# A change to a kernel

A Trainium2 kernel in raw Bass. Each change is traced through the code before it is run; then its result is given, and at the end why.

## The inputs

From the reference program:

~~~python
kernel_name = 'mk_xattn_ffn_d4_seqx_r8_6b7468'
~~~

The reference program's inputs, by name, type and shape:

~~~text
x: float32 [16, 256, 128]
ctx_1024: float32 [16, 64, 128]
mask_Bx1xSxS2_ik1: int32 [16, 1, 256, 64]
L0_xattn_Wq: float32 [128, 1024]
L0_xattn_Wk: float32 [128, 1024]
L0_xattn_Wv: float32 [128, 1024]
L0_xattn_Wo: float32 [1024, 128]
L0_xattn_bo: float32 [128]
L0_ffn_ln_g: float32 [128]
L0_ffn_ln_b: float32 [128]
L0_ffn_bn_g: float32 [128]
L0_ffn_bn_b: float32 [128]
L0_ffn_bn_mean: float32 [128]
L0_ffn_bn_var: float32 [128]
L0_ffn_Wr: float32 [128, 8]
L0_ffn_br: float32 [8]
L0_ffn_W_down: float32 [8, 128, 64]
L0_ffn_b_down: float32 [8, 64]
L0_ffn_W_up: float32 [8, 64, 128]
L0_ffn_b_up: float32 [8, 128]
L1_xattn_w_proj: float32 [128, 128]
L1_xattn_b_proj: float32 [128]
L1_ffn_gate_w: float32 [8, 128]
L1_ffn_gate_b: float32 [8]
L1_ffn_w1: float32 [8, 128, 176]
L1_ffn_b1: float32 [8, 176]
L1_ffn_w3: float32 [8, 128, 176]
L1_ffn_b3: float32 [8, 176]
L1_ffn_w2: float32 [8, 176, 128]
L1_ffn_b2: float32 [8, 128]
L1_ffn_sw1: float32 [128, 176]
L1_ffn_sb1: float32 [176]
L1_ffn_sw3: float32 [128, 176]
L1_ffn_sb3: float32 [176]
L1_ffn_sw2: float32 [176, 128]
L1_ffn_sb2: float32 [128]
L2_xattn_wq: float32 [128, 128]
L2_xattn_wk: float32 [128, 128]
L2_xattn_wv: float32 [128, 128]
L2_xattn_wo: float32 [128, 128]
L2_xattn_bo: float32 [128]
L2_ffn_sim_matrix: float32 [128, 16]
L2_ffn_gates: float32 [16]
L2_ffn_q_proj: float32 [16, 128, 128]
L2_ffn_k_proj: float32 [16, 128, 128]
L2_ffn_v_proj: float32 [16, 128, 128]
L2_ffn_o_proj: float32 [16, 128, 128]
L3_xattn_Wq: float32 [128, 128]
L3_xattn_bq: float32 [128]
L3_xattn_Wk: float32 [128, 128]
L3_xattn_bk: float32 [128]
L3_xattn_Wv: float32 [128, 128]
L3_xattn_bv: float32 [128]
L3_xattn_Wo: float32 [128, 128]
L3_xattn_bo: float32 [128]
L3_ffn_w_gate: float32 [384, 128]
L3_ffn_w_up: float32 [384, 128]
L3_ffn_w_down: float32 [128, 384]
~~~

## The kernel

This version passes the check below. Parts that the changes do not touch are left out, as marked.

~~~python
from contextlib import ExitStack
import concourse.bass as bass
from concourse import mybir
F32 = mybir.dt.float32
BF16 = mybir.dt.bfloat16
F32R = mybir.dt.float32r
I32 = mybir.dt.int32
ALU = mybir.AluOpType
ACT = mybir.ActivationFunctionType
AX = mybir.AxisListType
N_SUBLAYERS = 8
P = 128
B, S, SC = 16, 256, 64
TILES = B * S // P
TPI = 4
BPI = 2
ITERS = TILES // TPI
H = 16
PAIRS = H // 2
KEYS = H * SC
# ... lines 21 to 32 left out
        self.sem, self.base = sem, Signal.PRIME
    def at(self, n):
        return n + self.base
# ... lines 36 to 44 left out
class Program:
# ... lines 46 to 51 left out
    def end_block(self, counts):
        for name, n in counts.items():
            self.named[name].base += n
SIGNALS = [
    "ln_var", "ln_rstd", "ln_out", "ln_T", "xT_ready", "bias_added", "x_added",
    "ctx_ready", "kv_proj", "kv_ready", "khat_ready", "q_proj", "q_ready", "mask_ready",
    "scores", "shifted", "shifted_T", "probs", "heads_out", "heads_norm", "heads_T", "headsT_ready", "attn_proj",
    "dve_steps", "pool_steps", "act_steps", "ahead", "split", "up_scaled", "up_ready", "ctx_high", "ctx_split", "n_split", "q_split", "k_split", "khat_first", "x_split", "x_high", "x_loaded", "weights_qk", "inputs", "out_stored",
    "z_ready", "gate_logits", "gate_exp", "gate_ready", "gate_T", "gate_parts",
    "hidden", "hidden_b", "hidden_ready", "ffn_out", "ffn_outT", "ffn_outT_ready", "gate_bcast", "hidden_mul", "hidden_act",
# ... lines 62 to 68 stand in the diff
    for dst, src in pairs:
        eng.dma_start(dst, src).then_inc(signal.sem, 16)
def buffers(nc, ctx, tag):
    def sb(name, shape, dt=F32):
        return ctx.enter_context(nc.sbuf_tensor(f"{name}_{tag}", shape, dt))
    return sb
class Ahead:
# ... lines 76 to 82 left out
    def convert(self, pr, act):
        act.wait_ge(pr.sig("ahead").sem, pr.sig("ahead").at(16 * len(self.loads)))
        for dst, src in self.copies:
            pr.nc.scalar.activation(dst, src, ACT.Copy)
    def split(self, pr, pool):
        if self.splits:
            pool.wait_ge(pr.sig("ahead").sem, pr.sig("ahead").at(16 * len(self.loads)))
# ... lines 90 to 94 left out
    def counts(self):
        return dict(ahead=16 * len(self.loads), split=len(self.splits))
def ln_buffers(sb):
    return dict(stats=sb("stats", [P, TPI, 6]), mv=sb("mv", [P, 4, TPI]), mean=sb("mean", [P, TPI]),
                vareps=sb("vareps", [P, TPI]), rstd=sb("rstd", [P, TPI]))
LN_STEPS = 3
def layernorm_vector(pr, dve, steps, i, w, x4, xn):
    nc = pr.nc
    for c in range(TPI):
        ins = nc.vector.bn_stats(w["stats"][:, c, :], x4[:, c, :])
# ... lines 105 to 109 left out
    nc.vector.tensor_scalar(w["mean"][:], mv[:, 0, :], 0.5, None, ALU.mult)
    steps.done(nc.vector.scalar_tensor_tensor(mv[:, 3, :], mv[:, 1, :], 0.25, mv[:, 1, :], ALU.mult, ALU.mult))
    nc.vector.scalar_tensor_tensor(w["vareps"][:], mv[:, 2, :], 1.0 / P, mv[:, 3, :], ALU.mult, ALU.add)\
        .then_inc(pr.sig("ln_var").sem, 1)
def layernorm_apply(pr, dve, w, x4, xn):
    for c in range(TPI):
        ins = pr.nc.vector.tensor_scalar(xn[:, c, :], x4[:, c, :], w["mean"][:, c:c + 1], w["rstd"][:, c:c + 1],
                                         ALU.subtract, ALU.mult)
    return ins
def layernorm_pool(pr, pool, n, w):
    pool.wait_ge(pr.sig("ln_var").sem, pr.sig("ln_var").at(n))
    pr.nc.gpsimd.tensor_tensor(w["rstd"][:], w["vareps"][:], w["mhalf"][:, 0:TPI], ALU.pow).then_inc(pr.sig("ln_rstd").sem, 1)
# ... lines 122 to 126 left out
    return dict(stats=sb("stats", [P, TILES, 6]), mv=sb("mv", [P, 4, TILES]), mean=sb("mean", [P, TILES]),
                vareps=sb("vareps", [P, TILES]), rstd=sb("rstd", [P, TILES]), mhalf=sb("mhalf32", [P, TILES]))
def all_ln_vector(pr, dve, done, w, x_sb, k=1):
    nc, st, mv, z = pr.nc, w["stats"], w["mv"], pr.sig("stats_ready")
    for i in range(TILES):
        ins = nc.vector.bn_stats(st[:, i, :], x_sb[:, i, :])
# ... lines 133 to 137 left out
    nc.vector.tensor_scalar(w["mean"][:], mv[:, 0, :], 0.5, None, ALU.mult)
    done(nc.vector.scalar_tensor_tensor(mv[:, 3, :], mv[:, 1, :], 0.25, mv[:, 1, :], ALU.mult, ALU.mult))
    nc.vector.scalar_tensor_tensor(w["vareps"][:], mv[:, 2, :], 1.0 / P, mv[:, 3, :], ALU.mult, ALU.add)\
        .then_inc(pr.sig("ln_var").sem, 1)
# ... lines 142 to 149 left out
    pool.wait_ge(pr.sig("ln_var").sem, pr.sig("ln_var").at(k))
    for part in range(RSTD_PARTS):
        c = slice(part * RSTD_TILES, (part + 1) * RSTD_TILES)
        pr.nc.gpsimd.tensor_tensor(w["rstd"][:, c], w["vareps"][:, c], w["mhalf"][:, c], ALU.pow)\
            .then_inc(pr.sig("ln_rstd").sem, 1)
def wait_rstd(pr, dve, n, k=1):
    if n % RSTD_TILES == 0:
        dve.wait_ge(pr.sig("ln_rstd").sem, pr.sig("ln_rstd").at((k - 1) * RSTD_PARTS + n // RSTD_TILES + 1))
N_INPUTS = 16 * 5
def wide_attention(pr, x_sb, common, wt, ahead):
    nc, s = pr.nc, pr.sig
    T4 = TPI * P
    with ExitStack() as ctx:
        def sb(name, shape, dt=F32):
            return ctx.enter_context(nc.sbuf_tensor(f"{name}_a0", shape, dt))
        ident, ctxT = common["ident"], common["ctxT"]
        wqT, wkT, wvT, wo, bo = (wt[k] for k in ("wqT", "wkT", "wvT", "wo", "bo"))
# ... lines 167 to 172 left out
        xn, xT = sb("xn", [P, TPI, P]), sb("xT", [P, 2, T4])
# ... lines 174 to 178 left out
        psT = ctx.enter_context(nc.psum_tensor("psT_a0", [P, KEYS], F32))
# ... lines 180 to 226 left out
                pool.wait_ge(s("ln_out").sem, s("ln_out").at(j + 1))
# ... lines 228 to 252 left out
                    act.wait_ge(s("scores").sem, s("scores").at((j - 1) * TPI))
                    ins = nc.scalar.activation(xT[:, q, :], bank, ACT.Copy)
                elif kind == "k":
                    act.wait_ge(s("scores").sem, s("scores").at((j - 1) * TPI))
# ... lines 257 to 268 left out
                nc.scalar.activation(e[:, g % 4, :], e[:, g % 4, :], ACT.Exp, scale=float(SC) ** -0.5).then_inc(s("probs").sem, 1)
# ... lines 270 to 290 left out
        def _(pe):
# ... lines 292 to 305 left out
                    pe.wait_ge(s("ln_out").sem, s("ln_out").at(j + 1))
# ... lines 307 to 318 left out
            def scores(n, g):
                c, p = g % TPI, g // TPI % 2
                pe.wait_ge(s("shifted").sem, s("shifted").at(n - 1))
                for h in range(2):
                    ins = nc.tensor.matmul(psS[g % 2][:, h * 512:(h + 1) * 512], xT[:, p, c * P:(c + 1) * P],
                                           khat[:, p, c // 2, 8 * h:8 * h + 8, :], start=True, stop=True)
                ins.then_inc(s("scores").sem, 1)
# ... lines 326 to 333 left out
                pe.wait_ge(s("x_added").sem, s("x_added").at(n))
# ... lines 335 to 367 left out
        def _(dve):
# ... lines 369 to 378 left out
                ins.then_inc(s("ln_out").sem, 1)
            def largest(n, g):
                dve.wait_ge(s("scores").sem, s("scores").at(n + 1))
                nc.vector.tensor_reduce(smax[:, g % 2, :], by_head(psS[g % 2][:]), axis=AX.X, op=ALU.max)\
                    .then_inc(s("maxed").sem, 1)
# ... lines 384 to 390 left out
                dve.wait_ge(s("probs").sem, s("probs").at(n + 1))
# ... lines 392 to 400 left out
            def add(n):
                dve.wait_ge(s("attn_proj").sem, s("attn_proj").at(n + 1))
                xc = x_sb[:, bass.ds(n, 1), :].rearrange("p a d -> p (a d)")
                nc.vector.tensor_tensor(xc, xc, psC[:, 0:P], ALU.add).then_inc(s("x_added").sem, 1)
# ... lines 405 to 419 left out
            dve.wait_ge(s("ln_rstd").sem, s("ln_rstd").at(1))
            normalised_x(0, 0)
            for par in range(2):
                dve.wait_ge(s("q_ready").sem, s("q_ready").at(3 + par))
                nc.vector.tensor_tensor(nl[:, par::2, :], psS[par][:].rearrange("p (h d) -> p h d", h=PAIRS), nh[:, par::2, :],
                                        ALU.subtract).then_inc(s("n_split").sem, 1)
# ... lines 426 to 431 left out
            dve.wait_ge(s("ln_rstd").sem, s("ln_rstd").at(RSTD_PARTS))
            run_bodies(dve, step)
            add(TILES - 1)
    n4, n1 = ITERS * TPI, ITERS
    pr.end_block(dict(**ahead.counts, x_loaded=16, weights_qk=32, inputs=N_INPUTS, ln_var=1, ln_rstd=RSTD_PARTS, stats_ready=1, pool_steps=1, dve_steps=2, ctx_ready=n1, ctx_high=n1, ctx_split=n1, n_split=2, ln_out=n1,
                      bias_added=n1, front_out=PER_ITER * n1, front_ready=PER_ITER * n1, q_proj=4, q_ready=4, scores=n4, maxed=n4,
                      shifted=n4, probs=n4, summed=n4, sums_inverted=n4, normed=n4, probs_T=n4, pT_ready=n4, attn_proj=n4,
                      x_added=n4))
# ... lines 440 to 445 left out
GROUPS = 4
GF = P // GROUPS
GK = 4 * SC
ST = BPI * P
MAXROW = 3 * GF
def narrow_attention(pr, x_sb, common, dram, layer, wt, ahead):
    nc, s = pr.nc, pr.sig
    masked = layer == 2
    dv = P // H
    T4 = TPI * P
    with ExitStack() as ctx:
        def sb(name, shape, dt=F32):
            return ctx.enter_context(nc.sbuf_tensor(f"{name}_a{layer}", shape, dt))
        w = dict(common)
        ident, ctxT, sel, ones = common["ident"], common["ctxT"], common["sel"], common["ones32"]
        ws, cols, bo = (wt[f"{k}{layer}"] for k in ("ws", "cols", "bo"))
        wq, wk, wv, wo = (ws[:, k, :] for k in range(4))
# ... lines 463 to 466 left out
        ks = sb("ks", [P, 2, BPI, GROUPS, GK], F32R)
        xs = sb("xs", [P, 2, GROUPS, T4], F32R)
        qh, ql = sb("qh", [P, T4], F32R), sb("ql", [P, T4], F32R)
        vs = sb("vs", [P, 2, BPI, PAIRS, GF])
        xn, xT = sb("xn", [P, TPI, P]), sb("xT", [P, T4])
        mP = sb("mP", [P, 2, 2, P])
        probs = sb("probs", [P, 2, GROUPS, 2, ST])
        heads = sb("heads", [P, 2, ST])
# ... lines 475 to 477 left out
        psV = ctx.enter_context(nc.psum_tensor(f"psV_a{layer}", [P, T4], F32))
        psT = ctx.enter_context(nc.psum_tensor(f"psT_a{layer}", [P, T4], F32))
        psF = ctx.enter_context(nc.psum_tensor(f"psF_a{layer}", [P, T4], F32))
        psP = ctx.enter_context(nc.psum_tensor(f"psP_a{layer}", [P, T4], F32))
        block = ctx.enter_context(nc.Block())
        @block.sync
        def _(sp):
            sp.dma_start(probs[MAXROW:P, 0, :, 0, :], dram["kmax"]).then_inc(s("kmax").sem, 16)
            def load_mask(j):
                sp.wait_ge(s("mask_ready").sem, s("mask_ready").at(j))
                sp.dma_start(maskf[:, 0, :], dram["mask"][:, j, :]).then_inc(s("wraw").sem, 16)
                sp.dma_start(maskf[:, 1, :], dram["maskT"][:, j, :]).then_inc(s("wraw").sem, 16)
            def stack(j):
# ... lines 491 to 504 stand in the diff
                stack(j)
                if not j:
                    ahead.start(pr, sp)
                if masked and j + 1 < ITERS:
                    load_mask(j + 1)
        @block.gpsimd
        def _(pool):
            nc.gpsimd.memset(mP[:], 0.0).then_inc(s("mP_zeroed").sem, 1)
            nc.gpsimd.memset(vs[:], 0.0).then_inc(s("v_zeroed").sem, 1)
            def add_bias(j):
                pool.wait_ge(s("ln_out").sem, s("ln_out").at(j + 1))
                if layer == 3 and not j:
                    pool.wait_ge(s("bv_ready").sem, s("bv_ready").at(2))
# ... lines 518 to 525 stand in the diff
        def _(act):
            def keys_high(k):
                act.wait_ge(s("k_proj").sem, s("k_proj").at(k + 1))
                nc.scalar.activation(kh[:, k * T4:(k + 1) * T4], psY[k][:], ACT.Identity, bias=cols[:, 1:2])\
                    .then_inc(s("k_high").sem, 1)
            def front_x(j):
                act.wait_ge(s("ln_T").sem, s("ln_T").at(j + 1))
                nc.scalar.activation(xT[:], psF[:], ACT.Copy).then_inc(s("xT_ready").sem, 1)
# ... lines 534 to 540 stand in the diff
                if j >= 2:
                    act.wait_ge(s("heads_out").sem, s("heads_out").at(2 * (j - 1)))
                for b in range(BPI):
                    v = psF[:, b * P:(b + 1) * P].rearrange("p (g e a d) -> p g e a d", e=2, a=2, d=dv)
                    for e in range(2):
                        for a in range(2):
                            r, col = slice(a * SC, (a + 1) * SC), e * 2 * dv + a * dv
                            ins = nc.scalar.activation(vs[r, j % 2, b, e::2, col:col + dv], v[r, :, e, a, :], ACT.Copy)
                ins.then_inc(s("v_ready").sem, 1)
            def front_k(j, heads_of):
                act.wait_ge(s("k_spread").sem, s("k_spread").at(j + 1))
                if j >= 2:
                    act.wait_ge(s("scores_T").sem, s("scores_T").at(8 * (j - 1)))
                src = psP[0:MAXROW, :].rearrange("p (g b k) -> p b g k", g=GROUPS, b=BPI)
                for h in heads_of:
                    ins = nc.scalar.activation(ks[0:MAXROW, j % 2, :, :, h * SC:(h + 1) * SC], src, ACT.Copy,
                                               scale=common["rowmask"][0:MAXROW, h:h + 1])
                    ins.then_inc(s("k_ready").sem, 1)
            def max_rows(b):
# ... lines 560 to 566 stand in the diff
                if b >= 2:
                    act.wait_ge(s("heads_out").sem, s("heads_out").at(b - 1))
                nc.scalar.activation(probs[:, b % 2, g, :, :], psX[g % 2][:].rearrange("p (e t) -> p e t", e=2), ACT.Exp,
# ... lines 570 to 580 stand in the diff
            front_x(0)
            front_q(0)
# ... lines 583 to 588 stand in the diff
            for b in range(B):
# ... lines 590 to 607 stand in the diff
        @block.tensor
        def _(pe):
            ctx3 = ctxT[:].rearrange("p (b k) -> p b k", b=B)
            def keys(k):
                nc.tensor.matmul(psY[k][:], wk, ctx3[:, 8 * k:8 * k + 8, 0:SC], start=True, stop=True).then_inc(s("k_proj").sem, 1)
            def front_x(j):
                pe.wait_ge(s("ln_out").sem, s("ln_out").at(j + 1))
                for c in range(TPI):
                    ins = nc.tensor.transpose(psF[:, c * P:(c + 1) * P], xn[:, c, :], ident[:])
                ins.then_inc(s("ln_T").sem, 1)
            def front_q(j):
                pe.wait_ge(s("xT_ready").sem, s("xT_ready").at(j + 1))
                nc.tensor.matmul(psF[:], wq, xT[:], start=True, stop=True).then_inc(s("q_proj").sem, 1)
            def front_v(j):
                for b in range(BPI):
                    ins = nc.tensor.matmul(psF[:, b * P:(b + 1) * P], ctx3[:, 2 * j + b, :], wv, start=True, stop=True)
                ins.then_inc(s("v_proj").sem, 1)
            def front_k(j):
                for g in range(GROUPS):
                    for m, part in enumerate((kh, kl)):
                        ins = nc.tensor.matmul(psP[:, g * P:(g + 1) * P], sel[:, 4 * m + g, :], part[:, j * P:(j + 1) * P],
                                               start=m == 0, stop=m == 1)
                ins.then_inc(s("k_spread").sem, 1)
            def scores(b, h):
                j, p, c = b // 2, b % 2, h // 2
                n = 4 * b + h
                pe.wait_ge(s("maxed").sem, s("maxed").at(max(0, n - 1)))
                if masked:
                    nc.tensor.matmul(psY[h % 2][:], common["identb"][:],
                                     maskb[:, j % 2, 0, (2 * p + c) * SC:(2 * p + c + 1) * SC].unsqueeze(1).broadcast_to([P, 8, SC]),
                                     start=True, stop=False)
                for e in range(2):
                    g = 2 * (h % 2) + e
                    t = p * ST + c * P
# ... lines 642 to 659 stand in the diff
                pe.wait_ge(s("max_ready").sem, s("max_ready").at(b + 1))
                pe.wait_ge(s("probs").sem, s("probs").at(max(0, 4 * b + g - 1)))
                if masked:
                    nc.tensor.matmul(psX[g % 2][:], common["dup"][:, p, :],
                                     maskb[:, j % 2, 1, :].unsqueeze(1).broadcast_to([P, 2, ST]), start=True, stop=False)
                for e in range(2):
# ... lines 666 to 688 stand in the diff
            if layer == 3:
                pe.wait_ge(s("bv_ready").sem, s("bv_ready").at(1))
                nc.tensor.matmul(psP[:, 0:P], xT[:, 0:P], wo, start=True, stop=True).then_inc(s("bv_proj").sem, 1)
            front_x(0)
            front_q(0)
            pe.wait_ge(s("k_split").sem, s("k_split").at(2))
            if layer == 3:
                pe.wait_ge(s("bv_ready").sem, s("bv_ready").at(2))
# ... lines 697 to 762 stand in the diff
                dve.wait_ge(s("wraw").sem, s("wraw").at((j + 1) * 32))
                if j >= 2:
                    dve.wait_ge(s("scores_T").sem, s("scores_T").at(8 * (j - 1)))
                nc.vector.tensor_scalar(maskb[:, j % 2, :, :], maskf[:], 0.0, NEG, ALU.is_equal, ALU.mult)\
                    .then_inc(s("mask_ready").sem, 1)
            def front_xn(j):
                dve.wait_ge(s("ln_rstd").sem, s("ln_rstd").at(j + 1))
                dve.wait_ge(s("ln_T").sem, s("ln_T").at(j))
                layernorm_apply(pr, dve, w, tile4(x_sb, j), xn).then_inc(s("ln_out").sem, 1)
            def keys_low(k):
                dve.wait_ge(s("k_high").sem, s("k_high").at(k + 1))
                c = slice(k * T4, (k + 1) * T4)
                nc.vector.scalar_tensor_tensor(kl[:, c], psY[k][:], cols[:, 1:2], kh[:, c], ALU.add, ALU.subtract)\
                    .then_inc(s("k_split").sem, 1)
# ... lines 777 to 783 stand in the diff
                dve.wait_ge(s("scores").sem, s("scores").at(4 * b + h + 1))
                if b >= 2:
                    dve.wait_ge(s("max_T").sem, s("max_T").at(b - 1))
                col = MAXROW + 8 * (h % 2)
                nc.vector.tensor_reduce(mP[:, b % 2, h // 2, col:col + 8], psY[h % 2][:].rearrange("p (h k) -> p h k", h=8),
                                        axis=AX.X, op=ALU.max).then_inc(s("maxed").sem, 1)
            def normalise(b):
                dve.wait_ge(s("heads_out").sem, s("heads_out").at(b + 1))
                if b >= 2:
                    dve.wait_ge(s("attn_proj").sem, s("attn_proj").at(b - 1))
                nc.vector.reciprocal(heads[:, b % 2, :], psV[:, ST:2 * ST]).then_inc(s("sums_inverted").sem, 1)
                dve.wait_ge(s("sums_inverted").sem, s("sums_inverted").at(b + 1))
                nc.vector.tensor_tensor(heads[:, b % 2, :], psV[:, 0:ST], heads[:, b % 2, :], ALU.mult)\
                    .then_inc(s("heads_norm").sem, 1)
            def add(b):
# ... lines 799 to 805 stand in the diff
            front_xn(0)
            if layer == 3:
                dve.wait_ge(s("bv_proj").sem, s("bv_proj").at(1))
                nc.vector.tensor_tensor(bo[:], bo[:], psP[:, 0:P], ALU.add).then_inc(s("bv_ready").sem, 1)
            front_q(0)
# ... lines 811 to 847 stand in the diff
    if masked:
        counts.update(mask_ready=n1, wraw=32 * n1)
    if layer == 3:
        counts.update(bv_ready=2, bv_proj=1)
    pr.end_block(counts)
def first_max(nc, steps, src, onehot, top, scratch, desc):
    shape = list(src.shape)
    steps.done(nc.vector.tensor_reduce(top, src, axis=AX.X, op=ALU.max))
    steps.done(nc.vector.tensor_tensor(scratch, src, top.unsqueeze(2).broadcast_to(shape), ALU.is_equal))
    steps.done(nc.vector.tensor_tensor(scratch, scratch, desc.unsqueeze(1).broadcast_to(shape), ALU.mult))
    steps.done(nc.vector.tensor_reduce(top, scratch, axis=AX.X, op=ALU.max))
    steps.done(nc.vector.tensor_tensor(onehot, desc.unsqueeze(1).broadcast_to(shape), top.unsqueeze(2).broadcast_to(shape),
# ... lines 860 to 867 left out
def layer0_ffn_weights(nc, ctx, dram):
    sb = buffers(nc, ctx, "f0w")
    E, CH = 8, 4
# ... lines 871 to 875 left out
def layer0_ffn(pr, x_sb, common, wt):
    nc, s = pr.nc, pr.sig
    E, CH = 8, 4
    T4 = TPI * P
    with ExitStack() as ctx:
        def sb(name, shape, dt=F32):
            return ctx.enter_context(nc.sbuf_tensor(f"{name}_f0", shape, dt))
        ident = common["ident"]
        wd, wu, wr, br, bup, cols, desc = (wt[k] for k in ("wd", "wu", "wr", "br", "bup", "cols", "desc"))
        bn = sb("bn", [P, 4])
        xn, zT = sb("xn", [P, TILES, P]), sb("zT", [P, TILES * P])
# ... lines 887 to 890 left out
        gd, gb, ones = sb("gd", [E, B]), sb("gb", [E, B, P]), sb("ones8", [E, P])
# ... lines 892 to 895 left out
        psT = [ctx.enter_context(nc.psum_tensor(f"psT{c}_f0", [P, T4], F32)) for c in range(2)]
# ... lines 897 to 906 left out
        def _(act):
            nc.scalar.activation(bn[:, 0:1], cols[:, 0:1], ACT.Copy, bias=EPS).then_inc(s("act_steps").sem, 1)
            for i in range(ITERS):
                act.wait_ge(s("ln_T").sem, s("ln_T").at(i + 1))
# ... lines 911 to 931 left out
                pe.wait_ge(s("ln_out").sem, s("ln_out").at(i + 1))
# ... lines 933 to 935 left out
                ins.then_inc(s("ln_T").sem, 1)
# ... lines 937 to 948 left out
                pe.wait_ge(s("x_added").sem, s("x_added").at(b - 1))
# ... lines 950 to 970 left out
                ins = nc.vector.tensor_scalar(xn[:, n, :], x_sb[:, n, :], w["mean"][:, n:n + 1], w["rstd"][:, n:n + 1],
                                              ALU.subtract, ALU.mult)
# ... lines 973 to 981 left out
                ins = nc.vector.tensor_scalar(xn[:, n, :], xn[:, n, :], w["mean"][:, n:n + 1], w["rstd"][:, n:n + 1],
                                              ALU.subtract, ALU.mult)
                if n % TPI == TPI - 1:
                    ins.then_inc(s("ln_out").sem, 1)
# ... lines 986 to 1018 left out
                        .then_inc(s("x_added").sem, 1)
    pr.end_block(dict(act_steps=1, pool_steps=2, dve_steps=NST, ln_var=2, ln_rstd=2 * RSTD_PARTS, stats_ready=2,
                      ln_out=ITERS, ln_T=ITERS, z_ready=ITERS, scaled=1, gate_logits=2, gate_exp=1, gate_ready=1,
                      hidden=B, hidden_ready=B, ffn_out=B, x_added=B))
def layer1_ffn_weights(nc, ctx, dram):
    sb = buffers(nc, ctx, "f1w")
    E, NE, CH = L1_E, L1_E + 1, L1_CH
# ... lines 1026 to 1035 left out
def layer1_ffn(pr, x_sb, common, wt):
    nc, s = pr.nc, pr.sig
    E, NE, CH = L1_E, L1_E + 1, L1_CH
    T4 = TPI * P
    with ExitStack() as ctx:
        def sb(name, shape, dt=F32):
            return ctx.enter_context(nc.sbuf_tensor(f"{name}_f1", shape, dt))
        w = dict(common)
        ident = common["ident"]
        w1h, w1l, w3h, w3l, w2, cols, gw, gb, desc, b2, selb = (wt[k] for k in ("w1h", "w1l", "w3h", "w3l", "w2", "cols", "gw", "gb", "desc", "b2", "selb"))
        xn, xT = sb("xn", [P, TPI, P]), sb("xT", [P, 2, T4])
# ... lines 1047 to 1076 left out
        def _(act):
            def front_x(j, q):
                act.wait_ge(s("ln_T").sem, s("ln_T").at(j + 1))
                nc.scalar.activation(xh[:, q, :], psM[:], ACT.Copy)
                nc.scalar.activation(xT[:, q, :], psM[:], ACT.Copy).then_inc(s("xT_ready").sem, 1)
# ... lines 1082 to 1125 left out
        def _(pe):
            pe.wait_ge(s("pool_steps").sem, s("pool_steps").at(2))
            def front_x(j):
                pe.wait_ge(s("ln_out").sem, s("ln_out").at(j + 1))
                for c in range(TPI):
                    ins = nc.tensor.transpose(psM[:, c * P:(c + 1) * P], xn[:, c, :], ident[:])
                ins.then_inc(s("ln_T").sem, 1)
# ... lines 1133 to 1190 left out
                                pe.wait_ge(s("x_added").sem, s("x_added").at(j * TPI))
# ... lines 1192 to 1205 left out
            pe.wait_ge(s("x_added").sem, s("x_added").at((ITERS - 1) * TPI))
            out_T(ITERS - 1)
        @block.vector
        def _(dve):
# ... lines 1210 to 1215 left out
            def front_ln(j):
                steps = front_steps(j, 0)
                layernorm_vector(pr, dve, steps, j, w, tile4(x_sb, j), xn)
                return steps
            def front_xn(j):
                dve.wait_ge(s("ln_rstd").sem, s("ln_rstd").at(j + 1))
                layernorm_apply(pr, dve, w, tile4(x_sb, j), xn).then_inc(s("ln_out").sem, 1)
# ... lines 1223 to 1259 left out
            def add(j):
                dve.wait_ge(s("ffn_outT_ready").sem, s("ffn_outT_ready").at(j + 1))
                x4 = tile4(x_sb, j)
                nc.vector.tensor_tensor(x4, x4, psM[:].rearrange("p (c d) -> p c d", d=P), ALU.add)\
                    .then_inc(s("x_added").sem, TPI)
# ... lines 1265 to 1303 left out
    n1, n4 = ITERS, ITERS * TPI
    pr.end_block(dict(pool_steps=2, x_split=n1, dve_steps=NST * n1, ln_var=n1, ln_rstd=n1, ln_out=n1, ln_T=n1, xT_ready=n1,
                      gate_logits=2 * n1, gate_exp=n1, gate_ready=n1, gate_T=n1, gate_parts=n1, hidden=n1 * CH, hidden_b=n1 * CH,
                      hidden_mul=n1 * CH, hidden_act=n1 * CH, hidden_ready=n1 * CH, gate_bcast=n1 * CH, ffn_out=n1, ffn_outT=n1,
                      ffn_outT_ready=n1, x_added=n4))
def layer2_ffn_weights(nc, ctx, dram):
    sb = buffers(nc, ctx, "f2w")
    E = L2_E
# ... lines 1312 to 1323 left out
def layer2_ffn(pr, x_sb, common, wt):
    nc, s = pr.nc, pr.sig
    E = L2_E
    T4 = TPI * P
    with ExitStack() as ctx:
        def sb(name, shape, dt=F32):
            return ctx.enter_context(nc.sbuf_tensor(f"{name}_f2", shape, dt))
        w = dict(common)
        ident = common["ident"]
        wq, wk, wv, wo, sim, ones, sg, tri, desc, selb = (wt[k] for k in ("wq", "wk", "wv", "wo", "sim", "ones", "sg", "tri",
# ... lines 1334 to 1337 left out
        xn, xT = sb("xn", [P, TPI, P]), sb("xT", [P, 2, T4])
# ... lines 1339 to 1344 left out
        RING = 4
        xs = sb("xs", [P, RING, T4])
# ... lines 1347 to 1405 left out
        def _(act):
# ... lines 1407 to 1409 left out
                act.wait_ge(s("ln_out").sem, s("ln_out").at(j + 1))
# ... lines 1411 to 1413 left out
            def front_x(j, q):
                act.wait_ge(s("ln_T").sem, s("ln_T").at(j + 1))
                nc.scalar.activation(xT[:, q, :], psM[:], ACT.Copy).then_inc(s("xT_ready").sem, 1)
# ... lines 1417 to 1447 left out
                                         accum_out=rs[:, c:c + 1]).then_inc(s("probs").sem, 1)
                act.wait_ge(s("vT").sem, s("vT").at(j + 1))
                nc.scalar.activation(v[:].rearrange("p c d -> p (c d)"), psM[:], ACT.Copy).then_inc(s("v_ready").sem, 1)
# ... lines 1451 to 1468 left out
        def _(pe):
# ... lines 1470 to 1473 left out
            def front_x(j):
                pe.wait_ge(s("ln_out").sem, s("ln_out").at(j + 1))
                for c in range(TPI):
                    ins = nc.tensor.transpose(psM[:, c * P:(c + 1) * P], xn[:, c, :], ident[:])
                ins.then_inc(s("ln_T").sem, 1)
# ... lines 1479 to 1502 left out
            def scores(j):
                pe.wait_ge(s("qkv_ready").sem, s("qkv_ready").at(2 * j + 2))
                for c in range(TPI):
                    t, b = c % 2, c // 2
                    nk = P * (t + 1)
                    nc.tensor.matmul(psA[c][:, 0:nk], qkvT[:, 0, c * P:(c + 1) * P], qkvT[:, 1, b * S:b * S + nk], start=True, stop=False)
                    nc.tensor.matmul(psA[c][:, t * P:nk], common["identb"][:], tri[:], start=False, stop=True).then_inc(s("scores").sem, 1)
# ... lines 1510 to 1515 left out
                pe.wait_ge(s("v_ready").sem, s("v_ready").at(j + 1))
# ... lines 1517 to 1568 left out
                                pe.wait_ge(s("x_added").sem, s("x_added").at((j - 1) * TPI))
                            front_parts(j + 1)
                if is_last(j):
                    pe.wait_ge(s("x_added").sem, s("x_added").at((j - 1) * TPI))
# ... lines 1573 to 1588 left out
            pe.wait_ge(s("x_added").sem, s("x_added").at((ITERS - 1) * TPI))
            out_T(ITERS - 1)
        @block.vector
        def _(dve):
# ... lines 1593 to 1602 left out
            def front_ln(j):
                steps = Steps(dve, s("dve_steps"), j, NST)
                steps.k = 2
                layernorm_vector(pr, dve, steps, j, w, tile4(x_sb, j), xn)
# ... lines 1607 to 1610 left out
            def front_xn(j):
                dve.wait_ge(s("ln_rstd").sem, s("ln_rstd").at(j + 1))
                dve.wait_ge(s("ln_T").sem, s("ln_T").at(j))
                layernorm_apply(pr, dve, w, tile4(x_sb, j), xn).then_inc(s("ln_out").sem, 1)
# ... lines 1615 to 1659 left out
                    dve.wait_ge(s("scores").sem, s("scores").at(j * TPI + c + 1))
# ... lines 1661 to 1669 left out
            def add(j):
                dve.wait_ge(s("ffn_outT_ready").sem, s("ffn_outT_ready").at(j + 1))
                x4 = tile4(x_sb, j)
                nc.vector.tensor_tensor(x4, x4, psM[:].rearrange("p (c d) -> p c d", d=P), ALU.add)\
                    .then_inc(s("x_added").sem, TPI)
# ... lines 1675 to 1728 left out
    n1, n4 = ITERS, ITERS * TPI
    pr.end_block(dict(x_high=(E - 1) * n1, x_split=(E - 1) * n1, pool_steps=2 + n1, act_steps=2, dve_steps=2 + NST * n1, ln_var=n1, ln_rstd=n1, ln_out=n1,
                      ln_T=n1, xT_ready=n1, gate_logits=n1 + 1, gate_ready=n1 + 2, gate_exp=2 * n1, gate_T=n1, gate_parts=n1,
# ... lines 1732 to 1746 left out
def layer3_ffn(pr, x_sb, common, wt):
# ... lines 1748 to 1752 left out
    with ExitStack() as ctx:
        def sb(name, shape, dt=F32):
            return ctx.enter_context(nc.sbuf_tensor(f"{name}_f3", shape, dt))
        ident = common["ident"]
# ... lines 1757 to 1768 left out
        mean, rstd = w["mean"], w["rstd"]
# ... lines 1770 to 1773 left out
        def part(t, r):
# ... lines 1775 to 1789 left out
        with nc.Block() as block:
# ... lines 1791 to 1817 left out
            def _(dve):
# ... lines 1819 to 1830 left out
                def largest(i):
                    dve.wait_ge(s("ln_out").sem, s("ln_out").at(i + 1))
                    nc.vector.tensor_reduce(am[:, X, i:i + 1], xq[:, i % 2, 0, :], axis=AX.X, op=ALU.max,
                                            apply_absolute_value=True).then_inc(s("maxed").sem, 1)
# ... lines 1835 to 1851 left out
        with nc.Block() as block:
# ... lines 1853 to 1858 left out
            def _(pe):
                def project(i, k):
                    pe.wait_ge(s("quant").sem, s("quant").at(i + 1))
                    for n in range(NP):
                        pe.wait_ge(s("hidden_b").sem, s("hidden_b").at((i - 1) * NP + n + 1))
                        nc.tensor.matmul(PS[n][:], wT[:, n // NI, (n % NI) * P:(n % NI + 1) * P], xq[:, k, 0, :],
                                         start=True, stop=True).then_inc(s("hidden").sem, 1)
# ... lines 1866 to 1876 left out
            def _(dve):
# ... lines 1878 to 1883 left out
                def largest(i):
                    for k, kept in ((G, gt), (U, up)):
                        dve.wait_ge(s("hidden_b").sem, s("hidden_b").at(i * NP + (NI if k == G else NP)))
                        nc.vector.tensor_reduce(am[:, k, bass.ds(i, 1)], kept[:, :, bass.ds(i, 1), :].rearrange("p n a t -> p (n a) t"),
                                                axis=AX.XY, op=ALU.max, apply_absolute_value=True).then_inc(s("maxed").sem, 1)
# ... lines 1889 to 2010 left out
                def add(i, k):
                    dve.wait_ge(s("ffn_out").sem, s("ffn_out").at(i + 1))
                    x4 = tile4(x_sb, i)
                    nc.vector.scalar_tensor_tensor(x4, PS[k][:].rearrange("p (c d) -> p c d", d=P), scale[:, O:O + 1], x4,
                                                   ALU.mult, ALU.add).then_inc(s("x_added").sem, 1)
# ... lines 2016 to 2024 left out
def build(nc, dram, out):
    with ExitStack() as ctx:
# ... lines 2027 to 2029 left out
        x_sb = ctx.enter_context(nc.sbuf_tensor("x_sb", [P, TILES, P], F32))
        common = {}
        def csb(name, shape, dt=F32):
            common[name] = ctx.enter_context(nc.sbuf_tensor(name, shape, dt))
# ... lines 2034 to 2082 left out
def laid_out(inp):
# ... lines 2084 to 2096 left out
    kmax = np.zeros((GF, GROUPS, 4, SC), np.float32)
# ... lines 2098 to 2171 left out
~~~

## The check

Each version is built for the chip and then run in the instruction-level simulator with its race detector on. The run must end, and the outputs must be finite and agree with the reference within bounds. A version can fail by a data race, a semaphore race, a deadlock, NaN or inf, wrong values, a read of memory that it has not written, or a refusal by the build. The simulator fills memory that was never written with NaN and refuses most reads of bytes that still belong to an earlier tile. The race detector takes semaphore waits and drains, with what follows from them, as order. Queue order serves between TensorE's matmuls and transposes, except in the row-tile case below; on another engine it does not order a compute instruction's write after an earlier compute instruction's read, whatever the distance. It also counts as data races, when nothing orders them, two engines on one PSUM bank and 32-partition quadrant, reads included; two matmuls from different row tiles of one tiling mode into one bank and quadrant; and two Pool instructions in which different Q7 cores both read or both write the same 16 partitions, the cores being counted from each operand's start partition. A wait on an engine's compute instruction covers its earlier compute instructions. Most reads of SBUF or PSUM bytes last written under another tensor's name are refused, padding included.

## Change 1, to the kernel above

~~~diff
--- before.py
+++ after.py
@@ -62,7 +62,7 @@
     "scaled", "qkv", "qkv_ready", "vT", "v_ready", "maxed", "pT", "pT_ready", "ao", "ao_ready",
     "absmax", "gmax", "quant", "wraw", "routes_kept", "sums_inverted",
     "front_out", "front_ready", "stats_ready", "probs_T", "normed", "summed",
-    "k_proj", "k_high", "kmax", "kmax_ready", "stacked_low", "stacked", "mP_zeroed", "v_zeroed", "v_proj", "k_spread", "k_ready", "max_T", "max_ready",
+    "k_proj", "k_high", "kmax", "kmax_ready", "stacked", "mP_zeroed", "v_zeroed", "v_proj", "k_spread", "k_ready", "max_T", "max_ready",
     "scores_T", "bv_ready", "bv_proj",
 ]
 def load(eng, signal, pairs):
@@ -491,14 +491,11 @@
                 if j >= 2:
                     sp.wait_ge(s("scores_T").sem, s("scores_T").at(8 * (j - 1)))
                 sp.wait_ge(s("q_ready").sem, s("q_ready").at(j + 1))
-                for r in range(2):
-                    for g in range(GROUPS):
-                        sp.dma_start(xs[GF * r:GF * r + GF, j % 2, g, :].bitcast(F32), qh[GF * g:GF * g + GF, :].bitcast(F32))\
-                            .then_inc(s("stacked").sem, 16)
                 sp.wait_ge(s("q_split").sem, s("q_split").at(j + 1))
                 for g in range(GROUPS):
-                    sp.dma_start(xs[2 * GF:3 * GF, j % 2, g, :].bitcast(F32), ql[GF * g:GF * g + GF, :].bitcast(F32))\
-                        .then_inc(s("stacked_low").sem, 16)
+                    for r, part in enumerate((qh, qh, ql)):
+                        sp.dma_start(xs[GF * r:GF * r + GF, j % 2, g, :].bitcast(F32), part[GF * g:GF * g + GF, :].bitcast(F32))\
+                            .then_inc(s("stacked").sem, 16)
             if masked:
                 load_mask(0)
             for j in range(ITERS):
@@ -518,8 +515,17 @@
                 x4 = tile4(x_sb, j)
                 nc.gpsimd.tensor_tensor(x4, x4, bo[:].unsqueeze(1).broadcast_to([P, TPI, P]), ALU.add)\
                     .then_inc(s("bias_added").sem, 1)
+            def front_xn(j):
+                pool.wait_ge(s("ln_rstd").sem, s("ln_rstd").at(j + 1))
+                pool.wait_ge(s("ln_T").sem, s("ln_T").at(j))
+                for c in range(TPI):
+                    ins = nc.gpsimd.tensor_scalar(xn[:, c, :], x_sb[:, j * TPI + c, :], w["mean"][:, c:c + 1], w["rstd"][:, c:c + 1],
+                                                  ALU.subtract, ALU.mult)
+                ins.then_inc(s("ln_out").sem, 1)
             for j in range(ITERS):
                 layernorm_pool(pr, pool, j + 1, w)
+                if j:
+                    front_xn(j)
                 add_bias(j)
             ahead.split(pr, pool)
         @block.scalar
@@ -534,7 +540,7 @@
             def front_q(j):
                 act.wait_ge(s("q_proj").sem, s("q_proj").at(j + 1))
                 if j:
-                    act.wait_ge(s("stacked").sem, s("stacked").at(128 * j))
+                    act.wait_ge(s("stacked").sem, s("stacked").at(192 * j))
                 nc.scalar.activation(qh[:], psF[:], ACT.Identity, bias=cols[:, 0:1]).then_inc(s("q_ready").sem, 1)
             def front_v(j):
                 act.wait_ge(s("v_proj").sem, s("v_proj").at(j + 1))
@@ -560,7 +566,7 @@
                 act.wait_ge(s("max_T").sem, s("max_T").at(b + 1))
                 j, p = b // 2, b % 2
                 nc.scalar.activation(xs[MAXROW:P, j % 2, :, p * ST:(p + 1) * ST],
-                                     psT[MAXROW:P, 0:ST].unsqueeze(1).broadcast_to([P - MAXROW, GROUPS, ST]), ACT.Copy)\
+                                     psT[MAXROW:P, ST:2 * ST].unsqueeze(1).broadcast_to([P - MAXROW, GROUPS, ST]), ACT.Copy)\
                     .then_inc(s("max_ready").sem, 1)
             def exp(b, g):
                 act.wait_ge(s("scores_T").sem, s("scores_T").at(4 * b + g + 1))
@@ -570,11 +576,6 @@
                                      scale=float(dv) ** -0.5).then_inc(s("probs").sem, 1)
             for k in range(2):
                 keys_high(k)
-            act.wait_ge(s("kmax").sem, s("kmax").at(16))
-            for q in range(2):
-                for b in range(BPI):
-                    nc.scalar.activation(ks[MAXROW:P, q, b, :, :], probs[MAXROW:P, 0, :, 0, :], ACT.Copy)\
-                       .then_inc(s("kmax_ready").sem, 1)
             if layer == 3:
                 nc.scalar.activation(xT[:, 0:P], ident[:], ACT.Identity, bias=cols[:, 2:3], scale=0.0).then_inc(s("bv_ready").sem, 1)
                 act.wait_ge(s("bv_proj").sem, s("bv_proj").at(1))
@@ -583,6 +584,11 @@
             act.wait_ge(s("v_zeroed").sem, s("v_zeroed").at(1))
             front_k(0, range(4))
             front_v(0)
+            act.wait_ge(s("kmax").sem, s("kmax").at(16))
+            for q in range(2):
+                for b in range(BPI):
+                    nc.scalar.activation(ks[MAXROW:P, q, b, :, :], probs[MAXROW:P, 0, :, 0, :], ACT.Copy)\
+                        .then_inc(s("kmax_ready").sem, 1)
             front_x(1)
             max_rows(0)
             front_q(1)
@@ -590,18 +596,18 @@
                 j, p = b // 2, b % 2
                 exp(b, 0)
                 exp(b, 1)
+                if not p and j + 2 < ITERS:
+                    front_x(j + 2)
                 if not p and j + 1 < ITERS:
-                    front_k(j + 1, range(2))
+                    front_k(j + 1, range(1))
                 if p and j + 2 < ITERS:
                     front_q(j + 2)
                 exp(b, 2)
-                if not p and j + 1 < ITERS:
-                    front_k(j + 1, range(2, 4))
                 exp(b, 3)
                 if b + 1 < B:
                     max_rows(b + 1)
-                if not p and j + 2 < ITERS:
-                    front_x(j + 2)
+                if not p and j + 1 < ITERS:
+                    front_k(j + 1, range(1, 4))
                 if p and j + 1 < ITERS:
                     front_v(j + 1)
             ahead.convert(pr, act)
@@ -642,18 +648,18 @@
                     ins = nc.tensor.matmul(psY[h % 2][:, e * GK:(e + 1) * GK], xs[0:MAXROW, j % 2, g, t:t + P],
                                            ks[0:MAXROW, j % 2, p, g, :], start=not masked, stop=not masked or e == 1)
                 ins.then_inc(s("scores").sem, 1)
-            def stacks(j):
-                pe.wait_ge(s("stacked").sem, s("stacked").at(128 * (j + 1)))
-                pe.wait_ge(s("stacked_low").sem, s("stacked_low").at(64 * (j + 1)))
+            def stacks(j, half):
+                pe.wait_ge(s("stacked").sem, s("stacked").at(192 * j + 96 * (half + 1)))
                 pe.wait_ge(s("k_ready").sem, s("k_ready").at(4 * j + 4))
                 if masked:
                     pe.wait_ge(s("mask_ready").sem, s("mask_ready").at(j + 1))
             def max_T(b):
                 pe.wait_ge(s("maxed").sem, s("maxed").at(4 * b + 4))
+                pe.wait_ge(s("x_added").sem, s("x_added").at(max(0, b - 2)))
                 if b:
                     pe.wait_ge(s("max_ready").sem, s("max_ready").at(b))
                 for c in range(2):
-                    ins = nc.tensor.transpose(psT[:, c * P:(c + 1) * P], mP[:, b % 2, c, :], ident[:])
+                    ins = nc.tensor.transpose(psT[:, ST + c * P:ST + (c + 1) * P], mP[:, b % 2, c, :], ident[:])
                 ins.then_inc(s("max_T").sem, 1)
             def scores_T(b, g):
                 j, p = b // 2, b % 2
@@ -666,23 +672,24 @@
                     ins = nc.tensor.matmul(psX[g % 2][:, e * ST:(e + 1) * ST], ks[:, j % 2, p, g, e * P:(e + 1) * P],
                                            xs[:, j % 2, g, p * ST:(p + 1) * ST], start=not masked, stop=not masked or e == 1)
                 ins.then_inc(s("scores_T").sem, 1)
-            def heads_out(b):
+            def heads_out(b, part):
                 j, p = b // 2, b % 2
                 pe.wait_ge(s("probs").sem, s("probs").at(4 * b + 4))
                 pe.wait_ge(s("v_ready").sem, s("v_ready").at(j + 1))
                 if b:
                     pe.wait_ge(s("heads_norm").sem, s("heads_norm").at(b))
-                for part in range(2):
-                    for e in range(2):
-                        for g in range(GROUPS):
-                            left = ones[:, e, :] if part else vs[:, j % 2, p, 2 * g + e, :]
-                            ins = nc.tensor.matmul(psV[GF * g:GF * g + GF, part * ST:(part + 1) * ST], left,
-                                                   probs[:, b % 2, g, e, :], start=e == 0, stop=e == 1)
-                ins.then_inc(s("heads_out").sem, 1)
+                for e in range(2):
+                    for g in range(GROUPS):
+                        left = ones[:, e, :] if part else vs[:, j % 2, p, 2 * g + e, :]
+                        ins = nc.tensor.matmul(psV[GF * g:GF * g + GF, part * ST:(part + 1) * ST], left,
+                                               probs[:, b % 2, g, e, :], start=e == 0, stop=e == 1)
+                if part:
+                    ins.then_inc(s("heads_out").sem, 1)
             def project(b):
                 pe.wait_ge(s("heads_norm").sem, s("heads_norm").at(b + 1))
+                pe.wait_ge(s("max_ready").sem, s("max_ready").at(min(B, b + 3)))
                 for c in range(2):
-                    ins = nc.tensor.matmul(psP[:, c * P:(c + 1) * P], heads[:, b % 2, c * P:(c + 1) * P], wo, start=True, stop=True)
+                    ins = nc.tensor.matmul(psT[:, c * P:(c + 1) * P], heads[:, b % 2, c * P:(c + 1) * P], wo, start=True, stop=True)
                 ins.then_inc(s("attn_proj").sem, 1)
             for k in range(2):
                 keys(k)
@@ -697,66 +704,70 @@
             front_k(0)
             pe.wait_ge(s("q_split").sem, s("q_split").at(1))
             front_v(0)
-            pe.wait_ge(s("kmax_ready").sem, s("kmax_ready").at(4))
-            stacks(0)
-            for h in range(2):
-                scores(0, h)
+            stacks(0, 0)
+            scores(0, 0)
+            stacks(0, 1)
+            scores(0, 1)
+            pe.wait_ge(s("k_ready").sem, s("k_ready").at(4))
+            front_k(1)
             pe.wait_ge(s("v_ready").sem, s("v_ready").at(1))
             front_x(1)
-            for h in range(2, 4):
-                scores(0, h)
+            scores(0, 2)
+            scores(0, 3)
             max_T(0)
             front_q(1)
+            pe.wait_ge(s("kmax_ready").sem, s("kmax_ready").at(4))
             for b in range(B):
                 j, p = b // 2, b % 2
                 more = b + 1 < B
                 scores_T(b, 0)
+                if b >= 2:
+                    project(b - 2)
+                if more:
+                    stacks((b + 1) // 2, 0)
+                    scores(b + 1, 0)
+                    stacks((b + 1) // 2, 1)
+                    scores(b + 1, 1)
                 scores_T(b, 1)
-                if more:
-                    if p:
-                        stacks(j + 1)
-                    scores(b + 1, 0)
-                    scores(b + 1, 1)
-                if not p and j + 1 < ITERS:
-                    if b:
-                        pe.wait_ge(s("x_added").sem, s("x_added").at(b - 1))
-                    else:
-                        pe.wait_ge(s("k_ready").sem, s("k_ready").at(4))
-                    front_k(j + 1)
-                if p and j + 2 < ITERS:
-                    front_q(j + 2)
-                scores_T(b, 2)
-                if b:
-                    heads_out(b - 1)
-                if more:
-                    scores(b + 1, 2)
-                    scores(b + 1, 3)
-                scores_T(b, 3)
                 if not p and j + 2 < ITERS:
                     if j:
                         pe.wait_ge(s("v_ready").sem, s("v_ready").at(j + 1))
                     else:
                         pe.wait_ge(s("q_split").sem, s("q_split").at(2))
                     front_x(j + 2)
+                if b:
+                    heads_out(b - 1, 0)
+                if more:
+                    scores(b + 1, 2)
+                if b:
+                    heads_out(b - 1, 1)
+                if more:
+                    scores(b + 1, 3)
+                scores_T(b, 2)
+                scores_T(b, 3)
+                if more:
+                    max_T(b + 1)
+                if not p and j + 2 < ITERS:
+                    front_q(j + 2)
                 if p and j + 1 < ITERS:
                     if j + 2 < ITERS:
                         pe.wait_ge(s("q_split").sem, s("q_split").at(j + 3))
+                    else:
+                        pe.wait_ge(s("v_ready").sem, s("v_ready").at(j + 1))
                     front_v(j + 1)
-                if more:
-                    max_T(b + 1)
-                if b:
-                    if p or j + 1 == ITERS:
-                        pe.wait_ge(s("x_added").sem, s("x_added").at(b - 1))
-                    else:
-                        pe.wait_ge(s("k_ready").sem, s("k_ready").at(4 * j + 8))
-                    project(b - 1)
-            heads_out(B - 1)
+                if p and j + 2 < ITERS:
+                    pe.wait_ge(s("k_ready").sem, s("k_ready").at(4 * j + 8))
+                    front_k(j + 2)
+            project(B - 2)
+            for part in range(2):
+                heads_out(B - 1, part)
             pe.wait_ge(s("x_added").sem, s("x_added").at(B - 1))
             project(B - 1)
         @block.vector
         def _(dve):
             def front_ln(j):
                 steps = Steps(dve, s("dve_steps"), j, LN_STEPS)
+                dve.wait_ge(s("ln_out").sem, s("ln_out").at(j))
                 layernorm_vector(pr, dve, steps, j, w, tile4(x_sb, j), xn)
                 steps.end()
             def front_mask(j):
@@ -777,7 +788,7 @@
             def front_q(j):
                 dve.wait_ge(s("q_ready").sem, s("q_ready").at(j + 1))
                 if j:
-                    dve.wait_ge(s("stacked_low").sem, s("stacked_low").at(64 * j))
+                    dve.wait_ge(s("stacked").sem, s("stacked").at(192 * j))
                 nc.vector.scalar_tensor_tensor(ql[:], psF[:], cols[:, 0:1], qh[:], ALU.add, ALU.subtract)\
                     .then_inc(s("q_split").sem, 1)
             def largest(b, h):
@@ -799,7 +810,7 @@
                 dve.wait_ge(s("attn_proj").sem, s("attn_proj").at(b + 1))
                 dve.wait_ge(s("bias_added").sem, s("bias_added").at(b // 2 + 1))
                 xc = x_sb[:, 2 * b:2 * b + 2, :]
-                nc.vector.tensor_tensor(xc, xc, psP[:, 0:ST].rearrange("p (c d) -> p c d", c=2), ALU.add).then_inc(s("x_added").sem, 1)
+                nc.vector.tensor_tensor(xc, xc, psT[:, 0:ST].rearrange("p (c d) -> p c d", c=2), ALU.add).then_inc(s("x_added").sem, 1)
             front_ln(0)
             for k in range(2):
                 keys_low(k)
@@ -811,37 +822,33 @@
             front_ln(1)
             if masked:
                 front_mask(0)
-            front_xn(1)
             dve.wait_ge(s("mP_zeroed").sem, s("mP_zeroed").at(1))
-            for h in range(4):
+            for h in range(2):
+                largest(0, h)
+            front_ln(2)
+            for h in range(2, 4):
                 largest(0, h)
             front_q(1)
-            front_ln(2)
-            front_xn(2)
             for b in range(B):
                 j, p = b // 2, b % 2
-                for h in range(2):
-                    if b + 1 < B:
+                if b >= 2:
+                    add(b - 2)
+                if b + 1 < B:
+                    for h in range(4):
                         largest(b + 1, h)
                 if p and j + 2 < ITERS:
                     front_q(j + 2)
-                for h in range(2, 4):
-                    if b + 1 < B:
-                        largest(b + 1, h)
                 if b:
                     normalise(b - 1)
                 if not p and j + 3 < ITERS:
                     front_ln(j + 3)
-                if masked and not p and j + 1 < ITERS:
+                if masked and p and j + 1 < ITERS:
                     front_mask(j + 1)
-                if p and j + 3 < ITERS:
-                    front_xn(j + 3)
-                if b:
-                    add(b - 1)
+            add(B - 2)
             normalise(B - 1)
             add(B - 1)
     n1 = ITERS
-    counts = dict(**ahead.counts, k_proj=2, k_high=2, k_split=2, kmax=16, kmax_ready=4, stacked=128 * n1, stacked_low=64 * n1, mP_zeroed=1, v_zeroed=1, ln_var=n1, ln_rstd=n1, ln_out=n1,
+    counts = dict(**ahead.counts, k_proj=2, k_high=2, k_split=2, kmax=16, kmax_ready=4, stacked=192 * n1, mP_zeroed=1, v_zeroed=1, ln_var=n1, ln_rstd=n1, ln_out=n1,
                   bias_added=n1, ln_T=n1, xT_ready=n1, q_proj=n1, q_ready=n1, q_split=n1, v_proj=n1, v_ready=n1, k_spread=n1,
                   k_ready=4 * n1, scores=4 * B, maxed=4 * B, max_T=B, max_ready=B, scores_T=4 * B, probs=4 * B, heads_out=B,
                   sums_inverted=B, heads_norm=B, attn_proj=B, x_added=B, dve_steps=n1 * LN_STEPS)
~~~

### Trace

1. Hunks in order.
 - Signals: `stacked_low` is dropped.
 - SP `stack(j)`: 12 DMAs (g outer, r inner) now all add 16 to `stacked`, after both `q_ready` and `q_split`.
 - Pool: new `front_xn(j)` for j>=1 writes `xn`, increments `ln_out`.
 - ACT: `front_q` waits 192*j; `max_rows` reads `psT` columns ST:2*ST; the kmax copies move after `front_v(0)`; `front_x` and `front_k` move.
 - PE: `stacks(j, half)` waits `192 * j + 96 * (half + 1)`; `max_T` and `project` share the bank `psT`; `heads_out` is split by part; the loop is reordered.
 - DVE: `front_ln` waits `ln_out`; `add` reads `psT`; the loop is reordered; `front_mask(j + 1)` moves from even b to odd b.
 - Counts: stacked=192*n1.

2. Pool `front_xn`. Does the next `rstd` write overtake its reads? `layernorm_pool` for j+1 waits `ln_var` at j+2, which follows DVE `front_ln(j+1)`, and that waits `ln_out` at j+1, incremented by `front_xn(j)`. `mean` is covered by the same wait. `add_bias(j)` waits `ln_out` at j+1 before writing `x_sb`. Operands are SBUF only, so Pool's lack of PSUM access is respected. `ln_out` totals 1 from DVE plus 7 from Pool = 8, which matches n1. The later `xn` overwrite waits `ln_T` at j.

3. `psT`: 512 fp32 columns, 2 KiB, one bank, touched by PE, ACT and DVE. Can ACT `max_rows(b)` meet DVE `add(b-2)`? `project(b-2)` waits `max_ready` at b+1, so `max_rows(b)` is finished before `attn_proj` releases the add. `max_T(b+1)` waits `x_added` at b-1, so `add(b-2)` is finished before the bank is rewritten. At b=2: `project(0)` waits `max_ready` 3, `max_T(3)` waits `x_added` 1. At the end `project(14)` waits min(16,17)=16, and `project(15)` waits `x_added` 15. The chain holds.

4. `psF` order: x(j+2), q(j+2), v(j+1). For j>=1 `front_x(j+2)` waits `v_ready` at j+1, and for j=0 `q_split` at 2; q waits `xT_ready`; v waits `q_split` at j+3, which follows the ACT read through `q_ready`. For j=6, `v_ready` at 7 serves. `psP`: `front_k(j+2)` waits `k_ready` at 4j+8, and ACT fills those counts at the end of iteration 2j. Ordered.

5. kmax move: ACT reads `probs[MAXROW:P, 0, :, 0, :]`, and `exp(0, 0)` later overwrites it. PE waits `kmax_ready` at 4 before `scores_T(0, 0)`, and `exp` waits `scores_T`. `scores` reads only `ks[0:MAXROW]`, written by `front_k`. This order is closed.

6. `stacked`. SP issues 12 DMAs in a row for j=0 with no wait between them, each adding 16 to one semaphore: g=0 (r=0,1,2), g=1, g=2, g=3. `stacks(0, 0)` waits 96, and `scores(0, 0)` then reads `xs` groups g=0 and 1, i.e. the first six DMAs. Do the first six have to supply those 96? The Trainium skill, in DMA: Bandwidth & Descriptors, says completion is not FIFO per issuing engine and that two DMAs in flight on one semaphore let a wait pass on the later one's increments before the earlier has landed. The g=2 and g=3 DMAs are in flight together with the first six, since nothing on SP waits between g=1 and g=2. So 96 can be met by, for example, five of the first six and one of the last six. Nothing else orders the missing DMA with PE.

7. Could another wait on PE close it? `stacks(0, 0)` further waits only `k_ready` at 4 (ACT, not dependent on the DMAs) and, masked, `mask_ready`. `stacks(0, 1)` with 192 comes after `scores(0, 0)` has been issued. For later j the 96 steps recur: 192*j is known complete through `front_q`, but 192*j+96 is again half of twelve DMAs in flight. The removed arrangement waited only full totals, 128*(j+1) and 64*(j+1) on separate semaphores. The new wait is thus one that different increments can meet, in every narrow layer.

8. `front_mask` at odd b, layer 2. PE at b=1 calls `stacks(1, 0)`, which waits `mask_ready` at 2. DVE has run `front_mask(0)` only, giving 1; at b=0 the condition `masked and p` is false. At b=1 DVE first runs `largest(2, 0)`, which waits `scores` at 9. PE has given 8 (`scores(0, *)` and `scores(1, *)`), and the ninth, `scores(2, 0)`, stands behind `stacks(1, 0)`. DVE reaches `front_mask(1)` only after all four `largest` calls. PE and DVE wait on each other: a deadlock in the masked layer on any schedule.

9. Other waits for layers without a mask: PE b=1 `stacks(1, 0)` needs `k_ready` 8; ACT ends `front_k(1)` at b=0. `project(b-2)` needs `heads_norm` at b-1 from DVE iteration b-1. `front_ln(j+3)` waits `ln_out` at j+3; Pool `front_xn(j+2)` needs `ln_T` at j+2, from an earlier PE iteration. DVE `front_q(j+2)` at odd b waits on ACT `front_q`, whose PE part was issued at the even b. These proceed.

10. Weighing. Two faults stand. The half-total wait on `stacked` lies in the prologue of every narrow layer, so an unmasked one such as `layer == 3`, or a layer before the masked one, meets it; in layer 2 itself `stacks(0, 0)` also runs before the b=1 cycle. The condition that different DMAs can meet 96 holds whatever the timing, so a detector that judges order rather than luck should report it at its first use. The deadlock is certain, but it comes later, in layer 2 at b=1. If the detector accepted DMA increments from one queue as ordered, the deadlock would be the result. The order in which a detector report and a stop of the simulator reach the reader is not stated. The forecast is a semaphore race, with deadlock second.

Verdict before the run: it fails with a semaphore race (chance of passing: 2 in 100).

### Result

The version failed with a semaphore race.

~~~text
SemaphoreRace: PE (I-3817) waits for semaphore $183 stacked >= 104, which can be met by SP (I-3176) (incremented it to 24), SP (I-3177) (incremented it to 40), SP (I-3178) (incremented it to 56), SP (I-3179) (incremented it to 72), SP (I-3180) (incremented it to 88), SP (I-3181) (incremented it to 104) and also by SP (I-3180) (incremented it to 88), SP (I-3181) (incremented it to 104), SP (I-3182) (incremented it to 120), SP (I-3183) (incremented it to 136), SP (I-3184) (incremented it to 152), SP (I-3185) (incremented it to 168): on hardware the wait may pass after either.
~~~

## Trying a fix

Step 6 found it: 104 on `stacked` is 96 above the base 8, and I-3180 to I-3185 meet it as well as I-3176 to I-3181. Each pair of groups needs its own semaphore, waited at full totals. Step 8's cycle also needs `front_mask(j + 1)` back at even `b`.

~~~diff
--- before.py
+++ after.py
@@ -63,5 +63,5 @@
     "absmax", "gmax", "quant", "wraw", "routes_kept", "sums_inverted",
     "front_out", "front_ready", "stats_ready", "probs_T", "normed", "summed",
-    "k_proj", "k_high", "kmax", "kmax_ready", "stacked", "mP_zeroed", "v_zeroed", "v_proj", "k_spread", "k_ready", "max_T", "max_ready",
+    "k_proj", "k_high", "kmax", "kmax_ready", "stacked", "stacked_high", "mP_zeroed", "v_zeroed", "v_proj", "k_spread", "k_ready", "max_T", "max_ready",
     "scores_T", "bv_ready", "bv_proj",
 ]
@@ -496,5 +496,5 @@
                     for r, part in enumerate((qh, qh, ql)):
                         sp.dma_start(xs[GF * r:GF * r + GF, j % 2, g, :].bitcast(F32), part[GF * g:GF * g + GF, :].bitcast(F32))\
-                            .then_inc(s("stacked").sem, 16)
+                            .then_inc(s("stacked" if g < 2 else "stacked_high").sem, 16)
             if masked:
                 load_mask(0)
@@ -541,5 +541,6 @@
                 act.wait_ge(s("q_proj").sem, s("q_proj").at(j + 1))
                 if j:
-                    act.wait_ge(s("stacked").sem, s("stacked").at(192 * j))
+                    act.wait_ge(s("stacked").sem, s("stacked").at(96 * j))
+                    act.wait_ge(s("stacked_high").sem, s("stacked_high").at(96 * j))
                 nc.scalar.activation(qh[:], psF[:], ACT.Identity, bias=cols[:, 0:1]).then_inc(s("q_ready").sem, 1)
             def front_v(j):
@@ -650,5 +651,6 @@
                 ins.then_inc(s("scores").sem, 1)
             def stacks(j, half):
-                pe.wait_ge(s("stacked").sem, s("stacked").at(192 * j + 96 * (half + 1)))
+                landed = s("stacked_high" if half else "stacked")
+                pe.wait_ge(landed.sem, landed.at(96 * (j + 1)))
                 pe.wait_ge(s("k_ready").sem, s("k_ready").at(4 * j + 4))
                 if masked:
@@ -789,5 +791,6 @@
                 dve.wait_ge(s("q_ready").sem, s("q_ready").at(j + 1))
                 if j:
-                    dve.wait_ge(s("stacked").sem, s("stacked").at(192 * j))
+                    dve.wait_ge(s("stacked").sem, s("stacked").at(96 * j))
+                    dve.wait_ge(s("stacked_high").sem, s("stacked_high").at(96 * j))
                 nc.vector.scalar_tensor_tensor(ql[:], psF[:], cols[:, 0:1], qh[:], ALU.add, ALU.subtract)\
                     .then_inc(s("q_split").sem, 1)
@@ -843,5 +846,5 @@
                 if not p and j + 3 < ITERS:
                     front_ln(j + 3)
-                if masked and p and j + 1 < ITERS:
+                if masked and not p and j + 1 < ITERS:
                     front_mask(j + 1)
             add(B - 2)
@@ -849,5 +852,5 @@
             add(B - 1)
     n1 = ITERS
-    counts = dict(**ahead.counts, k_proj=2, k_high=2, k_split=2, kmax=16, kmax_ready=4, stacked=192 * n1, mP_zeroed=1, v_zeroed=1, ln_var=n1, ln_rstd=n1, ln_out=n1,
+    counts = dict(**ahead.counts, k_proj=2, k_high=2, k_split=2, kmax=16, kmax_ready=4, stacked=96 * n1, stacked_high=96 * n1, mP_zeroed=1, v_zeroed=1, ln_var=n1, ln_rstd=n1, ln_out=n1,
                   bias_added=n1, ln_T=n1, xT_ready=n1, q_proj=n1, q_ready=n1, q_split=n1, v_proj=n1, v_ready=n1, k_spread=n1,
                   k_ready=4 * n1, scores=4 * B, maxed=4 * B, max_T=B, max_ready=B, scores_T=4 * B, probs=4 * B, heads_out=B,
~~~

Every wait on either semaphore now asks for all six increments per stack. The next stack's DMAs follow `q_ready`, before which ACT waits for both totals, so they cannot race. `front_mask(1)` runs at `b` 0, ahead of PE's `stacks(1, 0)`. Both block totals are 96 * n1, and the signal list is as long as before the change. The `psT`, `psF` and `psP` chains recount as closed; the remaining risk is a hidden order in left-out lines. Chance of passing: 87 in 100.

The patched version passed the check.

The patched version passed, so waiting for the full six increments on each of two semaphores satisfies the detector; it was not run on a chip. Two semaphores are not the only cure: one semaphore waited at the full 192 before the first scores would also close the race, but `scores(0, 0)` would then wait for all twelve DMAs. This is a cure: each wait now asks for all the increments of its own six DMAs. It gives up one shared semaphore and the move of `front_mask(j + 1)` to odd `b`. No run tested the mask hunk alone, so step 8's deadlock was not seen.

## Why change 1 failed

The deciding rule is in the Trainium skill, on the page DMA: Bandwidth & Descriptors: completion is not FIFO per issuing engine, and two DMAs in flight on one semaphore can fill each other's count. A chip can be harmed: matmuls may read `xs` rows not yet landed. Before the change, separate semaphores and full totals, `128 * (j + 1)` and `64 * (j + 1)`, protected these reads.

The trace in hindsight. The decision came in step 6: twelve DMAs in flight on one semaphore, with a wait on half their sum. Step 7 ruled out any other wait. Step 6's example set, five of the first six and one of the last, is as valid as the printed one.

Step 8 named a second fault, the masked deadlock, which no run showed. The patched version lacks that cycle, since `not p` puts `front_mask(1)` at b=0.

The result settles step 10's doubt: the checker does not take DMA increments from one queue as ordered.

To carry over. When a change merges DMA semaphores or waits for part of a batch, check that every increment the wait does not count is ordered after the wait, or after the increments that the wait counts. An increment ordered after neither can meet the wait in place of a counted one.
